# A change to a kernel

A Trainium2 kernel in raw Bass. Each change is traced through the code before it is run; then its result is given, and at the end why.

## The inputs

The reference program's inputs, by name, type and shape:

~~~text
x: float32 [64, 256, 256]
adj: int32 [64, 256, 256]
L0_gnn_W: float32 [256, 256]
L0_gnn_a: float32 [512, 1]
L0_ffn_W_in: float32 [256, 1160]
L0_ffn_conv_w: float32 [640, 4]
L0_ffn_conv_b: float32 [640]
L0_ffn_dt_bias: float32 [8]
L0_ffn_A_log: float32 [8]
L0_ffn_D: float32 [8]
L0_ffn_norm_w: float32 [512]
L0_ffn_W_out: float32 [512, 256]
L0_ffn_W_lin: float32 [256, 256]
L0_ffn_b_lin: float32 [256]
L1_gnn_adj: float32 [1]
L1_gnn_weight: float32 [4, 256, 256]
L1_gnn_bias: float32 [256]
L1_ffn_gate_w: float32 [256, 8]
L1_ffn_gate_b: float32 [8]
L1_ffn_w1: float32 [8, 256, 1024]
L1_ffn_b1: float32 [8, 1024]
L1_ffn_w2: float32 [8, 1024, 256]
L1_ffn_b2: float32 [8, 256]
~~~

## The kernel

This version passes the check below. Parts that the changes do not touch are left out, as marked.

~~~python
from contextlib import ExitStack
import concourse.bass as bass
from concourse import mybir
ALU = mybir.AluOpType
ACT = mybir.ActivationFunctionType
F32 = mybir.dt.float32
BF16 = mybir.dt.bfloat16
I32 = mybir.dt.int32
F32R = mybir.dt.float32r
AX = mybir.AxisListType
# ... lines 11 to 17 stand in the diff
        return
    eng.wait_ge(sem, n)
class Chain:
# ... lines 21 to 24 left out
    def link(self, eng, ins, b, carrier=None):
        self.n += 1
        assert self.n <= self.per
        ins.then_inc(self.sem, 1)
        eng.wait_ge(self.sem, b * self.per + self.n)
        if carrier:
            carrier(eng)
    def end(self):
        assert self.n == self.per, self.n
def graph_mamba_moe(nc, io, out):
    x_d, xt_d, adj_d, adjt_d = io["x"], io["xT"], io["adj"], io["adjT"]
    NB, N, D = x_d.shape
    T = N // P
    DK = D // P
    DIN = io["L0_ffn_W_out"].shape[0]
    H = io["L0_ffn_D"].shape[0]
    HD = DIN // H
    XB = DIN // P
    CONVC = io["L0_ffn_conv_w"].shape[0]
    TAPS = io["L0_ffn_conv_w"].shape[1]
    NS = (CONVC - DIN) // 2
    CB = CONVC // P
    R = io["L1_gnn_weight"].shape[0]
    E = io["L1_ffn_gate_w"].shape[1]
# ... lines 49 to 52 left out
    SLOTS = E * CAP
# ... lines 54 to 57 left out
    SPARE = TILES * GROUP
# ... lines 59 to 62 left out
    WUP = D // P * FF + FB
    WDN = FB * D + D
    GX = D + E
# ... lines 66 to 73 stand in the diff
        def sb(name, shape, dt=F32):
# ... lines 75 to 94 stand in the diff
        ones_row = sb("ones_row", [P, N])
        mhalf = sb("mhalf", [P, T])
        BEATS = 384
# ... lines 98 to 100 left out
        WS = GX + 2 + E
        w_gc = sb("w_gc", [P, DK, WS])
        w_in = sb("w_in", [P, DK, 2 * DIN + 2 * NS + H])
# ... lines 104 to 108 left out
        a_neg = sb("a_neg", [P, 2])
# ... lines 110 to 121 left out
        base = sb("base", [P, E])
# ... lines 123 to 130 left out
        adj = pair("adj_sb", I32, N)
        adjt = pair("adjt_sb", I32, N)
# ... lines 133 to 144 left out
        xs = sb("xs", [P, XB, N])
        zs = sb("zs", [P, XB, N])
        bT, cT = sb("bT", [NS, N]), sb("cT", [NS, N])
        dt_abs, dt_exp, dt_ln = sb("dt_abs", [P, N]), sb("dt_exp", [P, N]), sb("dt_ln", [P, N])
        dt_pos, dt, dA, cs = sb("dt_pos", [P, N]), sb("dt", [P, N]), sb("dA", [P, N]), sb("cs", [P, N])
# ... lines 150 to 156 stand in the diff
            "p (i k d) -> p i k d", i=2, k=DK)
        y, y2 = sb("y", [P, XB, N]), sb("y2", [P, XB, N])
        y2h, y2s = sb("y2h", [P, 2, N]), sb("y2s", [P, N])
        x2, x2b = pair("x2", F32, GX), pair("x2b", F32, GX)
# ... lines 161 to 167 left out
        row = sb("row", [P, T, ROW])
        lg, lg2, ge, eq, rv = (sb(n_, [P, GT, E]) for n_ in ("lg", "lg2", "ge", "eq", "rv"))
        oh = sb("oh", [P, GT, E])
        ohb = sb("ohb", [P, GT, E], BF16)
        cum, cumo, limo = (sb(n_, [P, GT, E]) for n_ in ("cum", "cumo", "limo"))
        lmax, gsum, grec, gmax, rmax, prb, slot1, lm, kept, tr1, df, kd = (
            sb(n_, [P, GT]) for n_ in
            ("lmax", "gsum", "grec", "gmax", "rmax", "prb", "slot1", "lm", "kept", "tr1", "df", "kd"))
        prk = sb("prk", [P, GT, 2])
        slot = sb("slot", [P, GT], I32)
        tid = sb("tid", [P, GT], I32)
        mv[3], rstd[3] = row[:, :, GX:GX + 2], row[:, :, GX + 1]
# ... lines 180 to 211 left out
        built, rows_named, built_v, a_exp, a_ready = map(sem, ("built", "rows_named", "built_v", "a_exp", "a_ready"))
# ... lines 213 to 220 left out
        ch1, ch1b, ch2, ch3, ch4, chr_ = (Chain(sem(n_), k_) for n_, k_ in
# ... lines 222 to 231 left out
        g_made, g_ready, x_turned, xdt_ready, expo_made, decay_ready, m_ready, y_made = map(
            sem, ("g_made", "g_ready", "x_turned", "xdt_ready", "expo_made", "decay_ready",
                  "m_ready", "y_made"))
# ... lines 235 to 247 left out
        owner_ready, w_row_ready, rowi_ready, idr_in, idr_ready, ids_turned, ids_ready = map(
            sem, ("owner_ready", "w_row_ready", "rowi_ready", "idr_in", "idr_ready", "ids_turned", "ids_ready"))
# ... lines 250 to 255 stand in the diff
            return a.rearrange("(h o) -> h o", o=1)
        gb = io["L1_ffn_gate_b"].partition_broadcast(P)
# ... lines 258 to 304 left out
        def carry(eng):
            sites[0] += 1
            beat = beats[:, sites[0] % BEATS:sites[0] % BEATS + 1]
            if eng is pool_engine[0]:
                return nc.gpsimd.tensor_tensor(beat, mhalf[:, 0:1], mhalf[:, 0:1], ALU.mult)
            else:
                nc.vector.memset(beat, 0.0)
# ... lines 312 to 350 left out
        def _(sp):
# ... lines 352 to 355 left out
            def step(b1_, b2_, b3_, turn_):
                if b1_ is not None:
                    need(sp, noedge_ready, b1_)
# ... lines 359 to 362 left out
                if b2_ is not None:
                    need(sp, masks_ready, b2_)
                    sp.dma_start(adjt[:], adjt_v[b2_]).then_inc(adjt_in, 16)
                if b3_ is not None:
                    sp.wait_ge(x3_ready, b3_ + 1)
                    sp.dma_start(x3_v[b3_], row[:, :, 0:D]).then_inc(x3_out, 16)
                    sp.wait_ge(rstd_ready[3], b3_ + 1)
                    sp.dma_start(rows_v[b3_][:, :, 0:GX + 2], row[:, :, 0:GX + 2]).then_inc(rows_out, 16)
# ... lines 371 to 376 left out
        def _(pool):
            gp = nc.gpsimd
            pool_engine[0] = pool
            gp.memset(ones_row[:], 1.0)
            gp.memset(mhalf[:], -0.5)
            gp.memset(onesb[:], 1.0)
# ... lines 383 to 397 stand in the diff
            gp.iota(tokf[:], [[P, GT]], base=-GB * N, channel_multiplier=1, allow_small_or_imprecise_dtypes=True)
            gp.iota(tile_no[:], [[1, TILES]], base=0, channel_multiplier=0, allow_small_or_imprecise_dtypes=True)
            gp.iota(part_no[:], [[0, 1]], base=0, channel_multiplier=1, allow_small_or_imprecise_dtypes=True)
            gp.iota(steps[:], [[GROUP, TE]], base=0, channel_multiplier=0, allow_small_or_imprecise_dtypes=True)
            gp.iota(ids_init[:], [[1, (SLOTS + SPARE) // P]], base=NT,
                    channel_multiplier=(SLOTS + SPARE) // P).then_inc(built, 1)
            pool.wait_ge(built, 2)
            pool.dma_start(ids_d[0:SLOTS + SPARE, :].rearrange("(p f) o -> p (f o)", p=P), ids_init[:]).then_inc(ids_set, 16)
            def rsqrt(i, b):
                pool.wait_ge(var_ready[i], b + 1)
                gp.tensor_tensor(rstd[i][:], ve[i][:], mhalf[:], ALU.pow).then_inc(rstd_ready[i], 1)
            def place(g):
                pool.wait_ge(slot_ready, g + 1)
                carry(pool)
                for t in range(GT):
                    gp.indirect_dma_start(
                        ids_d, bass.IndirectOffsetOnAxis(slot[:, t:t + 1], 0), tid[:, t:t + 1], None,
                    ).then_inc(ids_out, 16)
            def edge_masks(first, last):
                for r in range(first, last):
                    ins = gp.tensor_scalar(masks[:, :, r, :], adjt[:], float(r + 1), None, ALU.is_equal)
                return ins
            def step(b1_, b2_, b3_, turn_):
# ... lines 421 to 436 left out
                if b1_ is not None:
# ... lines 438 to 440 left out
                    gp.tensor_scalar(noedge[:], adj[:], 0.0, NEG_BIG, ALU.is_le, ALU.mult).then_inc(noedge_ready, 1)
# ... lines 442 to 463 left out
                if b2_ is not None:
# ... lines 465 to 470 left out
                    gp.tensor_tensor(y2s[:], y2h[:, 0, :], y2h[:, 1, :], ALU.add).then_inc(y2s_ready, 1)
# ... lines 472 to 505 left out
            gp.indirect_dma_start(idr, None, ids_v, bass.IndirectOffsetOnAxis(rowi[:], 0)).then_inc(idr_in, 16)
# ... lines 507 to 517 left out
            for n in range(TILES):
                if n >= 1 and n + 1 < TILES:
                    pool.wait_ge(hid_ready, FB * n)
                    carry(pool)
                    fetch_up(n + 1)
                    pool.wait_ge(sum_ready, n)
                    carry(pool)
# ... lines 525 to 533 left out
        def _(act):
            def copy(dst, src):
                return nc.scalar.activation(dst, src, ACT.Copy)
            def tap(c, b):
                src = bank[6][:, 0:N] if c == XB else bank[3 + c // 2][:, (c % 2) * N:(c % 2 + 1) * N]
                return nc.scalar.activation(conv[:, c, :], src, ACT.Identity, bias=conv_b[:, c:c + 1],
                                            scale=conv_w[:, c, TAPS - 1:TAPS])
            act.dma_start(xT[:], xt_v[0]).then_inc(xt_in, 16)
# ... lines 542 to 547 stand in the diff
                act.wait_ge(h_made, 4 * b + i + 1)
                copy(hT[:, d, 512 * c:512 * (c + 1)], bank[6 + c][:, :]).then_inc(hT_ready, 1)
            def step(b1_, b2_, b3_, turn_):
# ... lines 551 to 554 left out
                if b2_ is not None:
                    if is_first(b2_):
                        act.wait_ge(mix_in, 16 * len(mix_loads))
                        nc.scalar.activation(a_neg[:, 0:1], a_log[:], ACT.Exp).then_inc(a_exp, 1)
                    act.wait_ge(proj_made, 5 * b2_ + 1)
                    need(act, dt_ready, b2_)
                    v = bank[6][:, N:2 * N]
                    nc.scalar.activation(dt_abs[:], v, ACT.Abs, bias=dt_b[:]).then_inc(dt_act, 1)
                    act.wait_ge(dt_act, 3 * b2_ + 1)
                    nc.scalar.activation(dt_exp[:], dt_abs[:], ACT.Exp, scale=-1.0).then_inc(dt_act, 1)
                    need(act, xs_ready, b2_)
# ... lines 566 to 572 left out
                if b3_ is not None:
                    act.wait_ge(xn2_ready, b3_ + 1)
                    need(act, h_made, 4 * b3_)
                    copy(xp[0][:], xn2[:]).then_inc(part_a, 1)
                if b2_ is not None:
                    act.wait_ge(dt_act, 3 * b2_ + 2)
                    nc.scalar.activation(dt_ln[:], dt_exp[:], ACT.Ln, bias=1.0).then_inc(dt_act, 1)
# ... lines 580 to 593 left out
                if b2_ is not None:
                    act.wait_ge(proj_made, 5 * b2_ + 4)
                    need(act, yz_ready, 2 * b2_)
# ... lines 597 to 599 left out
                if b2_ is not None:
                    act.wait_ge(conv_ready, 9 * b2_ + 3)
                    need(act, g_made, b2_)
                    nc.scalar.activation(bT[:], conv[0:NS, XB, :], ACT.Silu)
                    nc.scalar.activation(cT[:], conv[NS:P, XB, :], ACT.Silu).then_inc(bc_ready, 1)
                    act.wait_ge(conv_ready, 9 * b2_ + 9)
                    need(act, yd_ready, 2 * b2_)
                    nc.scalar.activation(xs[:], conv[:, 0:XB, :], ACT.Silu).then_inc(xs_ready, 1)
                    act.wait_ge(proj_made, 5 * b2_ + 5)
                    nc.scalar.activation(zs[:, 2:4, :], bank[2][:, :], ACT.Silu).then_inc(zs_ready, 1)
                if b1_ is not None:
                    act.wait_ge(s2_made, b1_ + 1)
                    need(act, e_ready, b1_)
                    for t in range(T):
                        ins = nc.scalar.activation(z[:, t, :], bank[7][:, 0:N], ACT.Identity, bias=s12[:, t, 0:1])
# ... lines 615 to 629 stand in the diff
                    for t in range(T):
                        nc.scalar.activation(prob[:, t, :], e[:, t, :], ACT.Exp, bias=nmax[:, t:t + 1],
                                             accum_out=esum[:, t:t + 1]).then_inc(prob_ready, 1)
                    act.wait_ge(prob_turned, b1_ + 1)
# ... lines 634 to 644 stand in the diff
                        act.wait_ge(proj_made, 5 * b2_ + 5)
                    copy(xn1T[:], bank[5][:, :]).then_inc(xn1T_ready, 1)
                if b2_ is not None:
                    need(act, y2s_ready, b2_)
# ... lines 649 to 657 left out
            def turn(n):
                for k in range(DK):
                    act.wait_ge(xg_turned, DK * n + k + 1)
                    ins = copy(xgT[:, k, :], bank[6 + k][:, 0:GROUP])
                ins.then_inc(xgT_ready, 1)
            def body(n, q, half, lap):
                act.wait_ge(up_in[q % 2], 16 * (half + 1))
                for f in range(FB):
                    act.wait_ge(up_made, FB * n + f + 1)
                    if f == 0 and not (isinstance(n, int) and n == 0):
                        need(act, down_made, TG * n)
                    nc.scalar.activation(hid(f), bank[f % 4][:, 0:GROUP], ACT.Relu,
                                         bias=b1[q % 2][:, f:f + 1]).then_inc(hid_ready, 1)
                if not (isinstance(n, int) and n == TILES - 1):
                    turn(n + 1)
            turn(0)
            tiles(act, body)
        @block.vector
        def _(dve):
            v = nc.vector
# ... lines 678 to 699 stand in the diff
                ins = v.scalar_tensor_tensor(w_gc[:, k, GX + 2:WS], bank[6][:, 0:E], -1.0 / D, gate_w[:, k, :], ALU.mult,
                                             ALU.add)
            ins.then_inc(gwc_ready, 1)
            dve.wait_ge(w_sum_made, 1)
            for k in range(DK):
                ins = v.scalar_tensor_tensor(w_gc[:, k, 0:D], bank[4][:, 0:D], -1.0 / D, w_gat[:, k, 0:D], ALU.mult,
                                             ALU.add)
# ... lines 707 to 711 left out
            carry(dve)
            for i in range(2):
                for k in range(DK):
                    v.tensor_tensor_reduce(junk[:, i, k, :], w_gc[:, k, 0:D], a_bc[:, i, :], 1.0, 0.0, ALU.mult,
                                           ALU.add, w_gc[:, k, GX + i:GX + i + 1])
            dve.wait_ge(gat_more_ready, 1)
            dve.wait_ge(more_sum_made, 1)
            for k in range(DK):
                ins = v.scalar_tensor_tensor(w_gc[:, k, D:GX], bank[4][:, D:GX], -1.0 / D, w_gat[:, k, D:GX], ALU.mult,
                                             ALU.add)
            ins.then_inc(w_gc_ready, 1)
            def deviation(i, src, chain, b):
                for t in range(T):
                    ins = v.bn_stats(stats[i][:, t, :], src[:, t, 0:D])
                chain.link(dve, ins, b, carry)
                for t in range(T):
                    ins = v.bn_aggr(mv[i][:, t, :], stats[i][:, t, :])
                chain.link(dve, ins, b)
                v.tensor_scalar(ve[i][:], mv[i][:, :, 1], EPS, None, ALU.add).then_inc(var_ready[i], 1)
            def normalise(i, dst, src, done, b):
                dve.wait_ge(rstd_ready[i], b + 1)
                for t in range(T):
                    ins = v.tensor_scalar(dst[:, t, :], src[:, t, 0:D], mv[i][:, t, 0:1], rstd[i][:, t:t + 1],
                                          ALU.subtract, ALU.mult)
                ins.then_inc(done, 1)
            def taps(blocks, b):
                first = {XB: 0, 0: 3, 2: 6}[blocks[0]]
                for k in range(1, TAPS):
                    for c in blocks:
                        src = bank[6][:, 0:N] if c == XB else bank[3 + c // 2][:, (c % 2) * N:(c % 2 + 1) * N]
                        ins = v.scalar_tensor_tensor(conv[:, c, k:N], src[:, 0:N - k], conv_w[:, c, TAPS - 1 - k:TAPS - k],
                                                     conv[:, c, k:N], ALU.mult, ALU.add)
                    ins.then_inc(conv_ready, 1)
# ... lines 745 to 753 stand in the diff
                chr_.start()
                dve.wait_ge(lg_in, GB * g + GB)
                lk(v.tensor_reduce(lmax[:], lg[:], AX.X, ALU.max))
                v.tensor_tensor(lg2[:], lg[:], three(lmax), ALU.subtract).then_inc(lg_ready, 1)
                dve.wait_ge(ge_ready, g + 1)
                v.tensor_reduce(gsum[:], ge[:], AX.X, ALU.add)
                lk(v.tensor_reduce(gmax[:], ge[:], AX.X, ALU.max))
                v.reciprocal(grec[:], gsum[:])
                lk(v.tensor_tensor(eq[:], ge[:], three(gmax), ALU.is_equal))
# ... lines 763 to 765 left out
                need(dve, cum_made, g)
                v.tensor_tensor(ohb[:], rev[:], three(rmax), ALU.is_equal).then_inc(oh_ready, 1)
                v.tensor_tensor(oh[:], rev[:], three(rmax), ALU.is_equal)
                need(dve, ids_out, 16 * GT * g)
                lk(v.tensor_scalar(tokf[:], tokf[:], float(GB * N), None, ALU.add))
                v.tensor_copy(tid[:], tokf[:])
                v.tensor_scalar(tr1[:], tokf[:], float(SLOTS + SPARE + 1), None, ALU.add)
            def counts(g):
                lk = lambda ins: chr_.link(dve, ins, g)
                dve.wait_ge(cum_made, g + 1)
                lk(v.tensor_tensor(cum[:], bank[7][:, 0:GT * E].rearrange("p (t e) -> p t e", t=GT),
                                   base[:].unsqueeze(1).broadcast_to([P, GT, E]), ALU.add))
                v.tensor_tensor(base[:], base[:], bank[7][:, GT * E:(GT + 1) * E], ALU.add).then_inc(base_ready, 1)
# ... lines 779 to 791 left out
            def remainder(b):
                dve.wait_ge(part_a, b + 1)
                v.tensor_tensor(xp[1][:], xn2[:], xp_hi, ALU.subtract).then_inc(part_v, 1)
            def step(b1_, b2_, b3_, turn_):
                for chain in (ch1, ch1b, ch2, ch3, ch4):
# ... lines 797 to 802 left out
                if b2_ is not None:
# ... lines 804 to 806 left out
                    v.tensor_scalar(dt_pos[:], bank[6][:, N:2 * N], dt_b[:], 0.0, ALU.add, ALU.max)
# ... lines 808 to 810 left out
                if b2_ is not None:
# ... lines 812 to 814 left out
                    if is_first(b2_):
                        dve.wait_ge(w_proj_made, 1)
                        for k in range(2):
# ... lines 818 to 831 stand in the diff
                    v.scalar_tensor_tensor(cs3[:], cs_m[:], less_mid[:], cs_r[:], ALU.mult,
                                           ALU.add).then_inc(cs_ready, 1)
                if b1_ is not None:
# ... lines 835 to 837 left out
                    ch1.link(dve, ins, b1_, carry)
                    dve.wait_ge(noedge_ready, b1_ + 1)
                    carry(dve)
                    for t in range(T):
                        ins = v.tensor_tensor_reduce(e[:, t, :], z[:, t, :], noedge[:, t, :], 1.0, -3e38, ALU.add,
                                                     ALU.max, emax[:, t:t + 1])
                    ch1.link(dve, ins, b1_)
# ... lines 845 to 850 left out
                if is_first(b2_):
                    dve.wait_ge(more_made, 1)
                    v.tensor_copy(w_rel[:, :, :, D:GX], bank[6][:, REL:REL + R * DK * E].rearrange(
                        "p (r k e) -> p r k e", r=R, k=DK))
# ... lines 855 to 865 stand in the diff
                if g_ is not None:
                    slots(g_)
                if b2_ is not None:
                    weigh(range(0, 2), b2_)
                if b1_ is not None:
                    dve.wait_ge(prob_ready, 2 * b1_ + 2)
                    ch1.link(dve, v.reciprocal(rsum[:], esum[:]), b1_)
# ... lines 873 to 884 left out
                    for t in range(T):
                        ins = v.scalar_tensor_tensor(x1[:, t, :], bank[t][:, 0:GX], rsum[:, t:t + 1],
                                                     x[:, t, :], ALU.mult, ALU.add)
# ... lines 888 to 894 left out
                if b2_ is not None:
                    for u in range(2):
                        dve.wait_ge(y_made, 2 * b2_ + 1 + u)
                        for j in (2 * u, 2 * u + 1):
                            ins = v.scalar_tensor_tensor(y[:, j, :], xs[:, j, :], d_col[:, j:j + 1],
                                                         bank[2 + u][:, (j % 2) * N:(j % 2 + 1) * N], ALU.mult,
                                                         ALU.add)
# ... lines 902 to 905 left out
                if b3_ is not None:
                    dve.wait_ge(gy_made, b3_ + 1)
# ... lines 908 to 914 stand in the diff
                    best_expert(g_)
                elif b3_ is not None:
                    dve.wait_ge(x3_ready, b3_ + 1)
                    deviation(3, row[:, :, 0:D], ch4, b3_)
                if b2_ is not None:
                    dve.wait_ge(out_made, b2_ + 1)
                    v.tensor_scalar(ve[4][:], bank[5][:, 0:T], 1.0 / DIN, EPS, ALU.mult, ALU.add).then_inc(var_ready[4], 1)
                if g_ is not None and b3_ is not None:
                    dve.wait_ge(x3_ready, b3_ + 1)
                    deviation(3, row[:, :, 0:D], ch4, b3_)
                if b2_ is not None:
# ... lines 926 to 928 left out
                    for t in range(T):
                        ins = v.scalar_tensor_tensor(x2[:, t, :], bank[(4, 2)[t]][:, 0:GX], rstd[4][:, t:t + 1],
                                                     x1b[:, t, :], ALU.mult, ALU.add)
# ... lines 932 to 967 left out
            v.tensor_scalar(w_row[:], owner[:], part_no[:], None, ALU.add).then_inc(w_row_ready, 1)
# ... lines 969 to 982 left out
            def body(n, q, half, lap):
# ... lines 984 to 1004 left out
                v.tensor_tensor(yo[i], yo[i], xg[q][:, :, 0:D], ALU.add).then_inc(yo_ready, 1)
# ... lines 1006 to 1008 left out
        def _(pe):
            mm, turn = nc.tensor.matmul, nc.tensor.transpose
# ... lines 1011 to 1045 left out
            def relate(t, relations):
                for r in relations:
                    for d in range(DK):
                        ins = mm(bank[6 + t][:, 0:GX], hT[:, d, r * N + t * P:r * N + (t + 1) * P],
                                 w_rel[:, r, d, :], start=r == 0 and d == 0, stop=r == R - 1 and d == DK - 1)
                return ins
            def count(g):
                pe.wait_ge(oh_ready, g + 1)
                mm(bank[7][:, 0:E], triub[:], ohb[:, 0, :], start=True, stop=True)
                mm(bank[7][:, E:(GT + 1) * E], onesb[:], ohb[:, 0:1, :].broadcast_to([P, GT, E]), start=True,
                   stop=False, skip_group_check=True)
                mm(bank[7][:, E:GT * E], triub[:], ohb[:, 1:GT, :], start=False, stop=False, skip_group_check=True)
                for j in range(1, GT):
                    ins = mm(bank[7][:, (j + 1) * E:(GT + 1) * E], onesb[:],
                             ohb[:, j:j + 1, :].broadcast_to([P, GT - j, E]), start=False, stop=j == GT - 1,
                             skip_group_check=True)
                ins.then_inc(cum_made, 1)
            def expo(heads, b):
                pe.wait_ge(cs_ready, b + 1)
                for h in heads:
                    if h == 0:
                        pe.wait_ge(zs_ready, 2 * b + 2)
                    elif h == 1:
# ... lines 1069 to 1088 stand in the diff
            def step(b1_, b2_, b3_, turn_):
                if b2_ is not None:
                    if is_first(b2_):
                        pe.wait_ge(mix_in, 16 * len(mix_loads))
                    pe.wait_ge(xn1T_ready, b2_ + 1)
                    need(pe, yd_ready, 2 * b2_)
                    if b3_ is not None:
                        need(pe, x3_ready, b3_)
                    project(bank[6][:, 0:N], DIN + DIN)
                    for k in range(DK):
                        ins = mm(bank[6][:, N:2 * N], w_dt[:, k, :], xn1T[:, k, :], start=k == 0, stop=k == DK - 1)
                    ins.then_inc(proj_made, 1)
                    for u in range(2):
                        if u == 1:
                            need(pe, x2_ready, b2_)
# ... lines 1104 to 1125 left out
                if b3_ is not None:
# ... lines 1127 to 1133 left out
                    for d in range(DK):
                        for c in range(2):
# ... lines 1136 to 1141 left out
                            for part in range(2):
                                if d == 0 and c == 0 and part == 1:
                                    pe.wait_ge(part_v, b3_ + 1)
                                for t in range(T):
                                    ins = mm(bank[6 + c][:, :], xp[part][:, t, d * P:(d + 1) * P],
# ... lines 1147 to 1153 left out
                if b1_ is not None:
# ... lines 1155 to 1157 left out
                    for t in range(T):
                        ins = mm(bank[7][:, t * P:(t + 1) * P], s12[:, t, 1:2].broadcast_to([P, P]), identf[:],
                                 start=True, stop=True)
                    ins.then_inc(s2_made, 1)
                if b3_ is not None:
                    relate(0, range(2, R))
                if b2_ is not None:
# ... lines 1165 to 1180 stand in the diff
                    for c in range(XB):
                        for k in range(DK):
                            mm(bank[6][:, PROJ + c * E:PROJ + (c + 1) * E], w_outT[:, k, c * P:(c + 1) * P],
                               w_lin[:, k, D:GX], start=k == 0, stop=k == DK - 1)
                    pe.wait_ge(rel_in, 16 * len(rel_loads))
                    for r in range(R):
                        for i in range(DK):
                            for k in range(DK):
                                j = REL + (r * DK + i) * E
                                ins = mm(bank[6][:, j:j + E], w_relT[:, r, k, i * P:(i + 1) * P], gwc[:, k, :],
# ... lines 1191 to 1196 left out
                if b1_ is not None:
                    pe.wait_ge(wh_ready, b1_ + 1)
                    for t in range(T):
                        pe.wait_ge(prob_ready, 2 * b1_ + t + 1)
                        for k in range(T):
                            ins = turn(bank[0][:, k * N + t * P:k * N + (t + 1) * P], prob[:, t, k * P:(k + 1) * P],
                                       identf[:])
                    ins.then_inc(prob_turned, 1)
                if is_first(b1_):
# ... lines 1206 to 1210 left out
                    for i in range(DK):
                        for k in range(DK):
                            mm(bank[6][:, (3 + i) * E:(4 + i) * E], w_linT[:, k, i * P:(i + 1) * P], gwc[:, k, :],
                               start=k == 0, stop=k == DK - 1)
                    for i in range(2):
                        for k in range(DK):
                            ins = mm(bank[6][:, (5 + i) * E:(6 + i) * E], b_cols[:, i, k:k + 1].broadcast_to([P, P]),
# ... lines 1218 to 1221 left out
                if b1_ is not None:
                    pe.wait_ge(probT_ready, b1_ + 1)
                    pe.wait_ge(wh_ready, b1_ + 1)
                    for t in range(T):
                        for k in range(T):
                            ins = mm(bank[t][:, 0:GX], probT[:, k, t * P:(t + 1) * P], wh[:, k, :],
                                     start=k == 0, stop=k == T - 1)
                    ins.then_inc(hp_made, 1)
                if b2_ is not None:
                    expo(range(4, H), b2_)
                if b3_ is not None:
                    relate(1, range(2, 3))
                if b1_ is not None and not is_last(b1_):
# ... lines 1235 to 1241 stand in the diff
                            for i in range(2):
                                h = 2 * j + i
                                ins = mm(bank[2 + j // 2][HD * i:HD * (i + 1), (j % 2) * N + t * P:(j % 2 + 1) * N],
                                         xdt[:, t, h * HD:(h + 1) * HD], decay[:, h, first:past], start=t == 0,
                                         stop=True, skip_group_check=t == 1)
                        if j % 2:
                            ins.then_inc(y_made, 1)
# ... lines 1249 to 1253 left out
                for t in range(T):
                    if b2_ is not None:
                        for j in range(XB):
                            if t == 0 and j % 2 == 0:
                                pe.wait_ge(yz_ready, 2 * b2_ + 1 + j // 2)
                            ins = mm(bank[(4, 2)[t]][:, 0:GX], y[:, j, t * P:(t + 1) * P], w_proj[:, j, :],
                                     start=j == 0, stop=j == XB - 1)
                if b2_ is not None:
# ... lines 1262 to 1264 left out
                    for t in range(T):
                        ins = mm(bank[5][:, t:t + 1], y2s[:, t * P:(t + 1) * P], ones_row[:, 0:1], start=True,
# ... lines 1267 to 1322 left out
def kernel(**inputs):
# ... lines 1324 to 1342 left out
    for name, a in given.items():
        arrays[f"in_{name}"] = a
        io[name] = nc.dram_tensor(f"in_{name}", a.shape, mybir.dt.from_np(a.dtype), kind="ExternalInput").ap()
# ... lines 1346 to 1352 left out
~~~

## The check

Each version is built for the chip and then run in the instruction-level simulator with its race detector on. The run must end, and the outputs must be finite and agree with the reference within bounds. A version can fail by a data race, a semaphore race, a deadlock, NaN or inf, wrong values, a read of memory that it has not written, or a refusal by the build. The simulator fills memory that was never written with NaN and refuses most reads of bytes that still belong to an earlier tile.

## Change 1, to the kernel above

~~~diff
--- before.py
+++ after.py
@@ -11,7 +11,7 @@
 P = 128
 EPS = 1e-5
 NEG_BIG = -9000000000000000.0
-NEG_MASK = -1e30
+TINY, MASKED = 2.0 ** -120, -2.0 ** 60
 SLOPE = 0.2
 def need(eng, sem, n):
     if isinstance(n, int) and n <= 0:
@@ -66,8 +66,9 @@
     ROW = GX + 4
     assert T == 2 and DK == 2 and XB == 4 and CB == XB + 1 and H == 2 * XB and 2 * NS == P
     assert R == 4 and E == 8 and CAP % GROUP == 0 and NT % GROUP == 0 and D % P == 0 and TILES <= P and NB % GB == 0 and NB >= 3 * GB
-    EXPO = (2, 5, 3, 4)
+    EXPO = (2, 3, 4, 5)
     TRI = N + P
+    GW = TRI + T * H
     ctx = ExitStack()
     with ctx:
         ctx.enter_context(nc.allow_non_contiguous_dma(reason="a few small vectors, one value to a partition"))
@@ -75,20 +76,22 @@
             return ctx.enter_context(nc.sbuf_tensor(name, shape, dt))
         def sem(name):
             return ctx.enter_context(nc.semaphore(name))
-        bank = [ctx.enter_context(nc.psum_tensor(f"bank{i}", [P, 512], F32)) for i in range(6)]
-        bank67 = ctx.enter_context(nc.psum_tensor("bank67", [P, 2, 512], F32))
-        bank += [bank67[:, i, :] for i in range(2)]
+        banks = ctx.enter_context(nc.psum_tensor("bank", [P, 8, 512], F32))
+        bank = [banks[:, i, :] for i in range(8)]
         rows_d = nc.dram_tensor("token_rows", [NT, ROW], F32, kind="Internal").ap()
         ids_d = nc.dram_tensor("slot_ids", [SLOTS + SPARE + NT, 1], I32, kind="Internal").ap()
         identf = sb("identf", [P, P])
-        identb = sb("identb", [P, P], BF16)
         onesb = sb("onesb", [P, P], BF16)
         triub = sb("triub", [P, P], BF16)
-        negmask = sb("negmask", [P, P], BF16)
         sel = sb("sel", [P, H // 4, P], BF16)
         selneg = sb("selneg", [P, H // 4, N], BF16)
         row_no = sb("row_no", [P, 1], I32)
-        row_head, row_quad, row_part = (sb(n_, [P, 1], I32) for n_ in ("row_head", "row_quad", "row_part"))
+        row_head, row_quad, row_part, row_mark = (sb(n_, [P, 1], I32) for n_ in
+                                                  ("row_head", "row_quad", "row_part", "row_mark"))
+        mark, named, used, minus_used, spare = (sb(n_, [P, 1]) for n_ in ("mark", "named", "used", "minus_used", "spare"))
+        raise_by, mask_by, first_mark, low, again = (sb(n_, [P, 1]) for n_ in
+                                                     ("raise_by", "mask_by", "first_mark", "low", "again"))
+        factors = sb("factors", [P, N])
         head_off = sb("head_off", [P, 1])
         mine, mine_neg = sb("mine", [P, H // 4]), sb("mine_neg", [P, H // 4])
         less_hi, less_mid = sb("less_hi", [P, 1]), sb("less_mid", [P, 1])
@@ -150,7 +153,8 @@
         cs3 = sb("cs3", [P, N], BF16)
         cs_h, cs_r, cs_m = sb("cs_h", [P, N], BF16), sb("cs_r", [P, N]), sb("cs_m", [P, N], BF16)
         xdt = pair("xdt", F32, DIN)
-        g = sb("g", [P, TRI + T * H])
+        place_no, marked = dt_abs[:], dt_exp[:, 0:P]
+        g, causal = sb("g", [P, GW]), sb("causal", [P, GW])
         dtT = g[:, TRI:TRI + T * H].rearrange("p (t h) -> p t h", t=T)
         decay = sb("decay", [P, H, TRI])
         junk = decay[:, :, :].rearrange("p h n -> p (h n)")[:, 0:2 * DK * D].rearrange(
@@ -250,6 +254,7 @@
         xgn_ready, xg_turned, xgT_ready, up_made, hid_ready, down_made, sum_ready, yo_ready = map(
             sem, ("xgn_ready", "xg_turned", "xgT_ready", "up_made", "hid_ready", "down_made", "sum_ready", "yo_ready"))
         che, chp = Chain(sem("dve_expert"), 5), Chain(sem("dve_plan"), 10)
+        expo_banks = banks[:, 2:4, :], banks[:, 4:6, :]
         def by_tile(a):
             return a.rearrange("(t p) d -> p t d", p=P)
         def col(a):
@@ -383,15 +388,16 @@
             gp.memset(prk[:], 0.0)
             for a, v in ((cpos, 1e4), (cneg, -1e4), (czero, 0.0)):
                 gp.memset(a[:], v)
-            gp.memset(negmask[:], 0.0)
-            gp.memset(identb[:], 0.0)
+            gp.memset(causal[:], 1.0)
             gp.memset(identf[:], 0.0).then_inc(built, 1)
             pool.wait_ge(built, 1)
-            for a in (identf, identb):
-                gp.affine_select(a[:], a[:], [[-1, P]], ALU.not_equal, 1.0, base=0, channel_multiplier=1)
+            gp.affine_select(identf[:], identf[:], [[-1, P]], ALU.not_equal, 1.0, base=0, channel_multiplier=1)
             gp.affine_select(triub[:], onesb[:], [[1, P]], ALU.is_ge, 0.0, base=0, channel_multiplier=-1)
-            gp.affine_select(negmask[:], negmask[:], [[1, P]], ALU.is_ge, NEG_MASK, base=0, channel_multiplier=-1)
+            for first in (0, N):
+                gp.affine_select(causal[:, first:first + P], causal[:, first:first + P], [[1, P]], ALU.is_ge, 0.0, base=0,
+                                 channel_multiplier=-1)
             gp.iota(row_no[:], [[0, 1]], base=0, channel_multiplier=1)
+            gp.iota(place_no, [[0, T], [1, P]], base=0, channel_multiplier=0, allow_small_or_imprecise_dtypes=True)
             gp.iota(base[:], [[CAP, E]], base=0, channel_multiplier=0, allow_small_or_imprecise_dtypes=True)
             gp.iota(lim[:], [[0, GT], [CAP, E]], base=CAP, channel_multiplier=0, allow_small_or_imprecise_dtypes=True)
             gp.iota(rev[:], [[0, GT], [-1, E]], base=E, channel_multiplier=0, allow_small_or_imprecise_dtypes=True)
@@ -542,6 +548,12 @@
             def gate_exponents(g):
                 act.wait_ge(lg_ready, g + 1)
                 nc.scalar.activation(ge[:], lg2[:], ACT.Exp).then_inc(ge_ready, 1)
+            def exponentials(j, b):
+                act.wait_ge(expo_made, 8 * b + 2 * j + 2)
+                if j == 0:
+                    need(act, y_made, 2 * b)
+                nc.scalar.activation(decay[:, 2 * j:2 * j + 2, :], expo_banks[j % 2][:, :, 0:TRI],
+                                     ACT.Exp).then_inc(decay_ready, 1)
             def h_part(i, b):
                 d, c = i // 2, i % 2
                 need(act, gy_made, b)
@@ -615,15 +627,11 @@
                     ins.then_inc(z_ready, 1)
                     need(act, hp_made, b1_)
                     need(act, x1_ready, b1_)
-                    for t in range(T):
-                        copy(x[:, t, D:GX], bank[t][:, GX + 2:WS])
+                    copy(x[:, :, D:GX], banks[:, 0:T, GX + 2:WS])
+                    for t in range(T):
                         ins = nc.scalar.activation(wh[:, t, :], bank[t][:, 0:GX], ACT.Copy, scale=rstd[0][:, t:t + 1])
                     ins.then_inc(wh_ready, 1)
                 nc.scalar.preload_act_table(ACT.Exp)
-                if b2_ is not None:
-                    act.wait_ge(g_made, b2_ + 1)
-                    need(act, m_ready, 4 * b2_)
-                    copy(g[:], bank[5][:, 0:TRI + T * H]).then_inc(g_ready, 1)
                 if b1_ is not None:
                     act.wait_ge(e_ready, b1_ + 1)
                     need(act, prob_turned, b1_)
@@ -634,11 +642,8 @@
                     need(act, hp_made, b1_)
                     copy(probT[:], bank[0][:, :]).then_inc(probT_ready, 1)
                 if b2_ is not None:
-                    for h in range(H):
-                        act.wait_ge(expo_made, 8 * b2_ + h + 1)
-                        if h == 0:
-                            need(act, y_made, 2 * b2_)
-                        nc.scalar.activation(decay[:, h, :], bank[EXPO[h % 4]][:, 0:TRI], ACT.Exp).then_inc(decay_ready, 1)
+                    for j in range(H // 2):
+                        exponentials(j, b2_)
                 if b1_ is not None:
                     act.wait_ge(xn1_turned, b1_ + 1)
                     if b2_ is not None:
@@ -678,22 +683,48 @@
             dve.wait_ge(built, 2)
             v.tensor_scalar(row_head[:], row_no[:], H - 1, None, ALU.bitwise_and)
             v.tensor_scalar(row_quad[:], row_no[:], 5, None, ALU.logical_shift_right)
+            v.tensor_scalar(row_mark[:], row_no[:], 31, 2, ALU.bitwise_and, ALU.logical_shift_left)
             v.tensor_scalar(row_part[:], row_no[:], 3, 3, ALU.logical_shift_right,
                             ALU.bitwise_and).then_inc(rows_named, 1)
             dve.wait_ge(rows_named, 1)
-            v.tensor_tensor(head_off[:], row_head[:], row_quad[:], ALU.subtract)
-            v.tensor_scalar(less_hi[:], row_part[:], 1.0, -1.0, ALU.is_ge, ALU.mult)
-            v.tensor_scalar(less_mid[:], row_part[:], 2.0, -1.0, ALU.is_ge, ALU.mult).then_inc(rows_named, 1)
+            v.tensor_copy(mark[:], row_mark[:])
+            v.tensor_scalar(named[:], row_part[:], 3.0, None, ALU.is_lt)
+            v.tensor_tensor(head_off[:], row_head[:], row_quad[:], ALU.subtract).then_inc(rows_named, 1)
             dve.wait_ge(rows_named, 2)
+            carry(dve)
             for u in range(H // 4):
-                v.tensor_scalar(mine[:, u:u + 1], head_off[:], 4.0 * u, None, ALU.is_equal)
-                ins = v.tensor_scalar(mine_neg[:, u:u + 1], head_off[:], 4.0 * u, -1.0, ALU.is_equal, ALU.mult)
+                ins = v.tensor_scalar(mine[:, u:u + 1], head_off[:], 4.0 * u, named[:], ALU.is_equal, ALU.mult)
             ins.then_inc(rows_named, 1)
             dve.wait_ge(rows_named, 3)
+            v.tensor_scalar(mine_neg[:], mine[:], -1.0, None, ALU.mult)
+            v.tensor_tensor(used[:], mine[:, 0:1], mine[:, 1:2], ALU.add).then_inc(rows_named, 1)
+            dve.wait_ge(rows_named, 4)
+            v.tensor_scalar(minus_used[:], used[:], -1.0, None, ALU.mult)
+            v.tensor_scalar(spare[:], used[:], -1.0, 1.0, ALU.mult, ALU.add).then_inc(rows_named, 1)
+            dve.wait_ge(rows_named, 5)
+            carry(dve)
+            v.tensor_scalar(less_hi[:], row_part[:], 1.0, minus_used[:], ALU.is_ge, ALU.mult)
+            v.tensor_scalar(less_mid[:], row_part[:], 2.0, minus_used[:], ALU.is_ge, ALU.mult)
+            v.tensor_scalar(first_mark[:], mark[:], 0.0, spare[:], ALU.is_equal, ALU.mult)
+            v.tensor_scalar(raise_by[:], spare[:], 1.0 / TINY, None, ALU.mult)
+            v.tensor_scalar(low[:], spare[:], TINY, None, ALU.mult)
+            v.tensor_scalar(mask_by[:], spare[:], MASKED, None, ALU.mult).then_inc(rows_named, 1)
+            dve.wait_ge(rows_named, 6)
+            carry(dve)
+            v.tensor_tensor(again[:], used[:], first_mark[:], ALU.add)
+            v.tensor_scalar(marked, place_no[:, 0:P], mark[:], mask_by[:], ALU.is_lt, ALU.mult)
+            v.tensor_scalar(factors[:], place_no, mark[:], raise_by[:], ALU.is_equal, ALU.mult).then_inc(rows_named, 1)
+            dve.wait_ge(rows_named, 7)
             carry(dve)
             for u in range(H // 4):
                 v.tensor_scalar(sel[:, u, :], ones_row[:, 0:P], mine[:, u:u + 1], None, ALU.mult)
-                v.tensor_scalar(selneg[:, u, :], ones_row[:], mine_neg[:, u:u + 1], None, ALU.mult)
+                v.tensor_scalar(selneg[:, u, 0:P], marked, mine_neg[:, u:u + 1], None, ALU.add)
+                v.tensor_scalar(selneg[:, u, P:N], ones_row[:, P:N], mine_neg[:, u:u + 1], None, ALU.mult)
+            v.tensor_scalar(factors[:], factors[:], 1.0, None, ALU.max).then_inc(rows_named, 1)
+            dve.wait_ge(rows_named, 8)
+            v.tensor_tensor(factors[:, 0:1], first_mark[:], low[:], ALU.max)
+            v.tensor_scalar(factors[:, P:P + 1], again[:], TINY, None, ALU.max).then_inc(rows_named, 1)
+            dve.wait_ge(rows_named, 9)
             dve.wait_ge(gat_in, 16 * len(gat_loads))
             dve.wait_ge(gate_sum_made, 1)
             for k in range(DK):
@@ -745,9 +776,10 @@
                     dve.wait_ge(conv_ready, 9 * b + first + k)
             def weigh(pairs, b):
                 for j in pairs:
-                    dve.wait_ge(decay_ready, 8 * b + 2 * j + 2)
-                    v.tensor_tensor(decay[:, 2 * j:2 * j + 2, :], decay[:, 2 * j:2 * j + 2, :],
-                                    g[:, 0:TRI].unsqueeze(1).broadcast_to([P, 2, TRI]), ALU.mult).then_inc(m_ready, 1)
+                    dve.wait_ge(decay_ready, 4 * b + j + 1)
+                    v.scalar_tensor_tensor(decay[:, 2 * j:2 * j + 2, :], decay[:, 2 * j:2 * j + 2, :], 1.0,
+                                           g[:, 0:TRI].unsqueeze(1).broadcast_to([P, 2, TRI]), ALU.min,
+                                           ALU.mult).then_inc(m_ready, 1)
             def best_expert(g):
                 lk = lambda ins: chr_.link(dve, ins, g)
                 three = lambda a: a[:].unsqueeze(2).broadcast_to([P, GT, E])
@@ -818,14 +850,14 @@
                             ins = v.tensor_copy(w_proj[:, 2 * k:2 * k + 2, 0:D], bank[6 + k].rearrange("p (c d) -> p c d", d=D))
                         ins.then_inc(w_proj_ready, 1)
                         dve.wait_ge(a_exp, 1)
-                        v.tensor_scalar(a_neg[:, 1:2], a_neg[:, 0:1], -1.0, None, ALU.mult).then_inc(a_ready, 1)
+                        v.tensor_scalar(a_neg[:, 1:2], a_neg[:, 0:1], minus_used[:], None, ALU.mult).then_inc(a_ready, 1)
                         dve.wait_ge(a_ready, 1)
                     dve.wait_ge(dt_act, 3 * b2_ + 3)
                     ins = v.tensor_tensor(dt[:], dt_pos[:], dt_ln[:], ALU.add)
                     ins.then_inc(dt_ready, 1)
                     dve.wait_ge(dt_ready, b2_ + 1)
                     ch2.link(dve, v.tensor_scalar(dA[:], dt[:], a_neg[:, 1:2], None, ALU.mult), b2_)
-                    ch2.link(dve, v.tensor_tensor_scan(cs[:], ones_row[:], dA[:], 0.0, ALU.mult, ALU.add), b2_)
+                    ch2.link(dve, v.tensor_tensor_scan(cs[:], factors[:], dA[:], 1.0, ALU.mult, ALU.add), b2_)
                     ch2.link(dve, v.tensor_copy(cs_h[:], cs[:]), b2_)
                     ch2.link(dve, v.scalar_tensor_tensor(cs_r[:], cs_h[:], less_hi[:], cs[:], ALU.mult, ALU.add), b2_)
                     ch2.link(dve, v.tensor_copy(cs_m[:], cs_r[:]), b2_)
@@ -855,11 +887,13 @@
                     v.tensor_copy(w_proj[:, :, D:GX], bank[6][:, PROJ:PROJ + XB * E].rearrange(
                         "p (c e) -> p c e", c=XB)).then_inc(more_ready, 1)
                 if b2_ is not None:
+                    dve.wait_ge(g_made, b2_ + 1)
+                    v.tensor_tensor(g[:], bank[3][:, 0:GW], causal[:], ALU.mult).then_inc(g_ready, 1)
                     dve.wait_ge(g_ready, b2_ + 1)
                     for t in range(T):
                         dve.wait_ge(x_turned, 2 * b2_ + t + 1)
                         ins = v.tensor_tensor(xdt[:, t, :].rearrange("p (h c) -> p h c", h=H),
-                                              bank[3 + t][:, :].rearrange("p (h c) -> p h c", h=H),
+                                              bank[4 + t][:, :].rearrange("p (h c) -> p h c", h=H),
                                               dtT[:, t, :].unsqueeze(2).broadcast_to([P, H, HD]), ALU.mult)
                         ins.then_inc(xdt_ready, 1)
                 g_ = to_slot(turn_)
@@ -908,7 +942,7 @@
                     dve.wait_ge(x2b_ready, b3_ + 1)
                     need(dve, x3_out, 16 * b3_)
                     need(dve, rows_out, 16 * b3_)
-                    ins = v.tensor_tensor(row[:, :, 0:GX], bank67[:, :, 0:GX], x2b[:], ALU.add)
+                    ins = v.tensor_tensor(row[:, :, 0:GX], banks[:, 6:8, 0:GX], x2b[:], ALU.add)
                     ins.then_inc(x3_ready, 1)
                 g_ = to_route(turn_)
                 if g_ is not None:
@@ -1069,20 +1103,20 @@
                         pe.wait_ge(g_ready, b + 1)
                     elif h in (2, 3):
                         pe.wait_ge(xdt_ready, 2 * b + h - 1)
-                    else:
-                        pe.wait_ge(decay_ready, 8 * b + h - 3)
-                    mm(bank[EXPO[h % 4]][:, :].rearrange("p (s l) -> p s l", s=T)[:, :, 0:P], identb[:],
-                       negmask[:].unsqueeze(1).broadcast_to([P, T, P]), start=True, stop=True)
+                    elif h % 2 == 0:
+                        pe.wait_ge(decay_ready, 4 * b + h // 2 - 1)
+                    q, u = h % 4, h // 4
+                    mm(bank[EXPO[q]][:, 0:N], sel[32 * q:32 * q + 32, u, :], cs3[32 * q:32 * q + 32, :],
+                       start=True, stop=False, skip_group_check=True)
+                for h in heads:
+                    q, u = h % 4, h // 4
+                    mm(bank[EXPO[q]][:, N:TRI], sel[32 * q:32 * q + 32, u, :], cs3[32 * q:32 * q + 32, P:N],
+                       start=True, stop=False, skip_group_check=True)
                 for first, width, s, l in ((0, N, 0, 0), (N, TRI - N, P, P)):
                     for h in heads:
                         q, u = h % 4, h // 4
-                        mm(bank[EXPO[q]][:, first:first + width], sel[32 * q:32 * q + 3 * H, u, :],
-                           cs3[32 * q:32 * q + 3 * H, l:N], start=False, stop=False, skip_group_check=True)
-                for first, width, s, l in ((0, N, 0, 0), (N, TRI - N, P, P)):
-                    for h in heads:
-                        q, u = h % 4, h // 4
-                        ins = mm(bank[EXPO[q]][:, first:first + width], cs3[32 * q:32 * q + 3 * H, s:s + P],
-                                 selneg[32 * q:32 * q + 3 * H, u, 0:width], start=False, stop=True,
+                        ins = mm(bank[EXPO[q]][:, first:first + width], cs3[32 * q:32 * q + 32, s:s + P],
+                                 selneg[32 * q:32 * q + 32, u, 0:width], start=False, stop=True,
                                  skip_group_check=True)
                         if s:
                             ins.then_inc(expo_made, 1)
@@ -1165,16 +1199,16 @@
                     pe.wait_ge(dt_ready, b2_ + 1)
                     pe.wait_ge(zs_ready, 2 * b2_ + 1)
                     pe.wait_ge(bc_ready, b2_ + 1)
-                    mm(bank[5][:, 0:N], bT[:, 0:P], cT[:], start=True, stop=True)
-                    mm(bank[5][:, N:TRI], bT[:, P:N], cT[:, P:N], start=True, stop=True)
-                    for t in range(T):
-                        ins = turn(bank[5][:, TRI + t * H:TRI + (t + 1) * H], dt[0:H, t * P:(t + 1) * P],
+                    mm(bank[3][:, 0:N], bT[:, 0:P], cT[:], start=True, stop=True)
+                    mm(bank[3][:, N:TRI], bT[:, P:N], cT[:, P:N], start=True, stop=True)
+                    for t in range(T):
+                        ins = turn(bank[3][:, TRI + t * H:TRI + (t + 1) * H], dt[0:H, t * P:(t + 1) * P],
                                    identf[0:H, 0:H])
                     ins.then_inc(g_made, 1)
                     pe.wait_ge(xs_ready, b2_ + 1)
                     for t in range(T):
                         for c in range(XB):
-                            ins = turn(bank[3 + t][:, c * P:(c + 1) * P], xs[:, c, t * P:(t + 1) * P], identf[:])
+                            ins = turn(bank[4 + t][:, c * P:(c + 1) * P], xs[:, c, t * P:(t + 1) * P], identf[:])
                         ins.then_inc(x_turned, 1)
                 if is_first(b2_):
                     pe.wait_ge(lin_more_ready, 1)
@@ -1235,7 +1269,7 @@
                     attend(0, b1_ + 1)
                     attend(1, b1_ + 1).then_inc(wh_made, 1)
                 if b2_ is not None:
-                    pe.wait_ge(decay_ready, 8 * b2_ + 8)
+                    pe.wait_ge(decay_ready, 4 * b2_ + 4)
                     for j in range(XB):
                         pe.wait_ge(m_ready, 4 * b2_ + j + 1)
                         for t, first, past in ((0, 0, N), (1, N, TRI)):
~~~

### Trace

1. Hunks in order.
- Constants: `NEG_MASK` goes; `TINY` = 2^-120 and `MASKED` = -2^60 come in.
- `EXPO` = (2, 3, 4, 5), and `GW = TRI + T * H`.
- PSUM becomes one tensor `banks` [P, 8, 512], with `bank[i]` as views. `identb` and `negmask` go; small [P, 1] columns and `factors` [P, N] arrive.
- `place_no` aliases `dt_abs`, `marked` aliases `dt_exp[:, 0:P]`, and `causal` is [P, GW].
- `expo_banks` are bank pairs 2:4 and 4:6.
- Pool builds `causal` and `place_no`.
- ACT: `exponentials(j, b)` handles two heads each, one copy takes both gate logits, and the `g` copy is removed.
- DVE setup: `rows_named` now goes to 9. `weigh` uses min and mult. `a_neg` uses `minus_used`, and the scan uses `factors` with initial 1.0. DVE now writes `g` from bank 3, and `xdt` reads banks 4 and 5.
- Residual sum reads `banks[:, 6:8]`.
- PE: `expo` is rewritten, G goes to bank 3, x transposes go to banks 4 and 5, and the `decay_ready` target is 4b+4.

2. Constants and rows. N = 256, P = 128, TRI = 384, H = 8, GW = 400 columns, within 512. In quadrant q, `mine[u]` is 1 where (row & 7) - q = 4u and part < 3. For q = 1 these are local rows 1, 9, 17 (u = 0) and 5, 13, 21 (u = 1). The other 26 rows are spare, each with `mark` = 4 × local row, 0 to 124.

3. Do the spare rows get the right scan? For a used row, `factors[:, 0]` = max(0, 0) = 0, so state = 0·1 + dA. At column P, `again` = 1 and the sum carries on. For a spare row with mark 20, column 0 holds TINY and the state is 2^-120. Column 20 holds 2^120, giving 1. Column 128 holds TINY, and column 148 raises it to 1 again. For spare mark 0, `first_mark` = 1 at columns 0 and P. The addend is zero there through `minus_used`. `less_hi` and `less_mid` are zero on spare rows, so `cs3` is 1 or 2^-120, both exact in bf16. The scheme is sound.

4. Does the mask cover what it must? `marked` gives -2^60 where l < mark, so the product with `cs3[k, s]` is huge and negative whenever a mark m has l < m <= s. Gaps are 4, or 8 where a used row removes a mark. Entries inside a gap with l < s survive, bounded by `ALU.min` against 1.0 and zeroed by `causal`, whose affine_select keeps l >= s in columns 0:128 and 256:384. Columns 128:256 of `selneg` hold only `mine_neg`, which suits s in the first half and l in the second.

5. Setup order on DVE. `named`, `minus_used`, `spare`, `mark`, `mask_by` and `raise_by` serve as pointer scalars. Each is read after a `rows_named` wait followed by `carry(dve)`: counts 2, 5 and 6. Counts 3, 4 and 8 feed tensor inputs only. Nine increments match the nine waits. The final column writes into `factors` follow wait 8, after the full-width max.

6. Aliases: `place_no` is written on Pool before the last iota that raises `built` to 2, and DVE waits for 2. ACT later writes `dt_abs` after `proj_made`, whose projection needs `xn1T_ready`. The DVE steps that feed it come after setup, so the readers have finished. The iota pattern has two free dims of 2 and 128 against a [P, 256] view: 256 elements either way. Whether the builder wants equal ranks is not shown.

7. Semaphores for the pairs. `exponentials(0)` waits for `expo_made` 8b+2, `(3)` for 8b+8. Four `decay_ready` increments per b: `weigh` waits 4b+j+1. In the second batch, h = 4 (banks 2, 3) waits 4b+1, and h = 6 (banks 4, 5) waits 4b+2. In the first batch, h = 0 waits for zs out of bank 2, h = 1 for `g_ready` and bank 3, and h = 2, 3 for `xdt_ready` 2b+1 and 2b+2. The counts agree, and DVE reaches `g_ready` without needing `expo`. No cycle appears in the printed lines.

8. Bank 3 for G: the taps of conv blocks 0 and 1 also read bank 3. PE waits `dt_ready`, `zs_ready` 2b+1 and `bc_ready`; the last needs only conv 9b+3. Whether DVE's taps of blocks 0 and 1 precede `dt_ready` lies in left-out lines, so this stays open and carries no verdict.

9. Now the accumulation flags in `expo(range(0, 4), b)`, one bank at a time. For h = 0 in bank 2:
- first loop: `mm(bank[EXPO[q]][:, 0:N], sel..., start=True, stop=False, ...)` writes cs[l] into columns 0:256 and sets their bits;
- second loop: `mm(bank[EXPO[q]][:, N:TRI], ..., start=True, stop=False, ...)` writes columns 256:384 of the same bank, all 128 partitions;
- third loop: `start=False` on 0:256, then on 256:384.

Does the second start leave the bits of 0:256 alone? The Trainium skill's PSUM page says that a `first_mm` matmul clears the written bits of the whole 2 KiB bank over the quadrants it writes, whichever bytes it names, and leaves the data. So after loop two, columns 0:256 hold cs[l] with clear bits, and 256:384 have set bits. The loop-three matmul with `start=False` on 0:256 therefore overwrites, leaving -cs[s] plus the mask, while the one on 256:384 adds correctly. `skip_group_check=True` silences any group check. The replaced code had one `start=True` over all 384 columns and only `start=False` after it, so this clearing is new.

10. Does another line rescue it? Heads 4 to 7 repeat the same pattern in all four banks. In TensorE program order the second start always follows the first. The exponent for s in 0:128 becomes -cs[s]. Because cs is negative, this is positive, its exp exceeds 1, and `ALU.min` with 1.0 caps it at 1. Decay in columns 0:256 becomes 1 for every l >= s instead of exp(cs[l] - cs[s]). For l = s the right value is 1, but for l = 200, s = 10 the decay is lost. These values feed `y` directly, so x2 and everything after it change. An exp that overflows is also capped to 1, so products stay finite.

11. Remaining places. The combined `copy(x[:, :, D:GX], banks[:, 0:T, GX + 2:WS])` moves [P, 2, 8] on both sides. `banks[:, 6:8, 0:GX]` equals the former `bank67` view. The `g` multiply has one PSUM input, and `g` is protected from the previous `weigh` by DVE's wait for `y_made`, which PE raises after its waits for `m_ready`. PSUM totals 8 banks as before. `relate` and `count` are untouched.

12. Weighing: the lost first term in step 9 is certain on every schedule and every batch, and yields finite wrong decay. The bank 3 timing in step 8 and the iota rank in step 6 are only possible. A raw inf in `decay` before the min is possible with large steps, but it is capped. The forecast is wrong values from `expo`'s second `start=True` in the same bank.

Verdict before the run: it gives wrong values (chance of passing: 5 in 100).

### Result

The version produced NaN or inf.

~~~text
NonfiniteError: dt.float32@bank_set+1024:[[4096, 128], [512, 2], [1, 384]]_acted has 11584 nonfinite elements, 11.783854166666668%
~~~

## Trying a fix

Step 9 found this fault. Its second `start=True` leaves columns 0:256 at -cs[s] plus the mask. The message is `exponentials` reading `banks[:, 2:4, 0:TRI]` (offset 1024, 2 by 384 columns): 11584 exponentials overflow before `ALU.min` can cap them. Finishing each column range before starting the next keeps both terms.

~~~diff
--- before.py
+++ after.py
@@ -1109,9 +1109,10 @@
                     mm(bank[EXPO[q]][:, 0:N], sel[32 * q:32 * q + 32, u, :], cs3[32 * q:32 * q + 32, :],
                        start=True, stop=False, skip_group_check=True)
-                for h in heads:
-                    q, u = h % 4, h // 4
-                    mm(bank[EXPO[q]][:, N:TRI], sel[32 * q:32 * q + 32, u, :], cs3[32 * q:32 * q + 32, P:N],
-                       start=True, stop=False, skip_group_check=True)
                 for first, width, s, l in ((0, N, 0, 0), (N, TRI - N, P, P)):
+                    if s:
+                        for h in heads:
+                            q, u = h % 4, h // 4
+                            mm(bank[EXPO[q]][:, N:TRI], sel[32 * q:32 * q + 32, u, :], cs3[32 * q:32 * q + 32, P:N],
+                               start=True, stop=False, skip_group_check=True)
                     for h in heads:
                         q, u = h % 4, h // 4
~~~

Columns 0:256 now receive both terms before the second start clears their bits, and that start leaves their data. The same happens for 256:384, so exponents are cs[l] - cs[s] plus the mask, positive only inside short gaps. `expo_made` still rises once per head, after both ranges. Remaining risks are a very steep cs inside a gap, which could still overflow, and the bank 3 timing left open in step 8. Both look smaller than the cured fault. Chance of passing: 85 in 100.

The patched version passed the check.

The run confirms that keeping both terms in columns 0:256 removes the nonfinite exponentials; the patched version was not run on a chip. The patch cures the fault: both starts stay, but the second now follows the completed sum of `0:N`. It adds no wait and gives up only the issue of all `sel` matmuls ahead of the `selneg` ones. The bank 3 timing of step 8 was not tested alone.

## Why change 1 failed

The deciding rule is on the Trainium skill's PSUM page: a start clears the written bits of the whole 2 KiB bank on the quadrants that it writes, and keeps the data. A second start therefore harms a sum that is still open, and leaves a finished one in other columns intact. Before the change each bank had one start per head, the mask matmul, and everything after it ran with `start=False`.

A chip would be harmed too: by that page it drops the same term. `ALU.min` would cap an inf at 1, but the decay would still be wrong (not run).

The trace in hindsight. Step 9 found the true cause, and the patched version bears it out. One detail of it is false: the replaced `start=True` did not cover all 384 columns. Its view `[:, :, 0:P]` of `s=T` rows of 256 wrote only columns 0:128 and 256:384, and columns 128:256 were first written by a `start=False` matmul onto clear bits. That it was the only start for a head in its bank still holds.

The error in the forecast is in steps 10 and 12. Step 10 says "An exp that overflows is also capped to 1, so products stay finite", and step 12 sets aside "A raw inf in `decay` before the min". That assumed only the products matter. The check fails on NaN or inf on the way, and the activation writes `decay` before `weigh` applies `ALU.min`.

Step 10 had already made the exponent -cs[s], a sum over up to 128 positions without the cancelling cs[l]. How large it gets depends on inputs, so overflow was likely rather than certain, but it should have ranked above a later comparison of outputs.

The doubts of steps 8 and 6 about bank 3 and the iota concern lines that the patched version leaves unchanged, and it passed with them.

To carry over. When several column ranges of one bank are summed on the same quadrant, check that no start for one range falls while another range's sum is still open. When a term that kept an exponent small is lost, follow the Exp output itself before any later clamp.
